# A change to a kernel

A Trainium2 kernel in raw Bass. Each change is traced through the code before it is run; then its result is given, and at the end why.

## The inputs

The reference program's inputs, by name, type and shape:

~~~text
x: float32 [128, 128, 256]
ctx_1024: float32 [128, 128, 256]
L0_xattn_ln1_g: float32 [256]
L0_xattn_ln1_b: float32 [256]
L0_xattn_ln2_g: float32 [256]
L0_xattn_ln2_b: float32 [256]
L0_xattn_ln3_g: float32 [256]
L0_xattn_ln3_b: float32 [256]
L0_xattn_a1_wq: float32 [256, 256]
L0_xattn_a1_wk: float32 [256, 256]
L0_xattn_a1_wv: float32 [256, 256]
L0_xattn_a1_wo: float32 [256, 256]
L0_xattn_a1_bo: float32 [256]
L0_xattn_a2_wq: float32 [256, 256]
L0_xattn_a2_wk: float32 [256, 256]
L0_xattn_a2_wv: float32 [256, 256]
L0_xattn_a2_wo: float32 [256, 256]
L0_xattn_a2_bo: float32 [256]
L0_xattn_ff_w1: float32 [256, 2048]
L0_xattn_ff_b1: float32 [2048]
L0_xattn_ff_w2: float32 [1024, 256]
L0_xattn_ff_b2: float32 [256]
L0_xattn_d_q1: float32 [1]
L0_xattn_d_k1: float32 [1]
L0_xattn_d_v1: float32 [1]
L0_xattn_d_w1: float32 [1]
L0_xattn_d_q2: float32 [1]
L0_xattn_d_k2: float32 [1]
L0_xattn_d_v2: float32 [1]
L0_xattn_d_w2: float32 [1]
~~~

## The kernel

This version passes the check below. Parts that the changes do not touch are left out, as marked.

~~~python
from contextlib import ExitStack
import concourse.bass as bass
from concourse import mybir
F32, F32R, BF16, F16 = mybir.dt.float32, mybir.dt.float32r, mybir.dt.bfloat16, mybir.dt.float16
I8, U8, U16, I32 = mybir.dt.int8, mybir.dt.uint8, mybir.dt.uint16, mybir.dt.int32
ALU = mybir.AluOpType
ACT = mybir.ActivationFunctionType
AX = mybir.AxisListType
P = 128
NB, D, H = 128, 256, 16
DH = D // H
C = D // P
GS = 4
TOK = GS * P
NG = NB // GS
FF = 4 * D
FB = FF // P
# ... lines 18 to 22 left out
JOBS = [
    [("ctxT", 0), ("ctxT", 1), ("down", 1)],
    [("k2", 0), ("wo2", 2)],
    [("k2", 1), ("v2", 0)],
    [("v2", 1), ("wo2", 3)],
    [("ln2T", 0), ("ln2T", 1), ("down", 2)],
    [("q2", 0), ("q2", 1), ("wo1", 0)],
    [("ln3T", 0), ("ln3T", 1), ("down", 3)],
    [("wo1", 1), ("gate", 0), ("gate", 1), ("gate", 2), ("gate", 3)],
    [("up", 0), ("up", 1), ("ln1T", 0), ("ln1T", 1)],
    [("wo1", 2), ("up", 2), ("up", 3)],
    [("q1", 0), ("q1", 1)],
    [("wo1", 3), ("gate", 4), ("gate", 5), ("gate", 6), ("gate", 7)],
    [("up", 4), ("up", 5), ("k1", 0)],
    [("k1", 1), ("up", 6)],
    [("up", 7), ("v1", 0), ("wo2", 0)],
    [("v1", 1), ("wo2", 1), ("down", 0)],
# ... lines 40 to 42 left out
SLOT = {job: n for n, job in enumerate(job for step in JOBS for job in step)}
def group_of(kind, arg):
    if kind in ("ln1T", "q1", "k1", "v1"):
        return 1
    if kind == "wo1":
        return 0
    if kind in ("ctxT", "k2", "v2", "ln2T", "q2"):
        return -1
    if kind == "wo2":
# ... lines 52 to 55 left out
class Iteration:
    def __init__(self, i, like):
        self.i, self.like = i, like
        self.jobs = {}
        for step in JOBS:
            for kind, arg in step:
                if 0 <= like + group_of(kind, arg) < NG:
                    self.jobs[kind, arg] = len(self.jobs)
    def has(self, offset):
        return 0 <= self.like + offset < NG
    def step_jobs(self, t):
        return [j for j in JOBS[t] if j in self.jobs]
    def jobs_before(self):
        first = min(self.like, FIRST_FULL)
        before = sum(len(Iteration(k, k).jobs) for k in range(-1, first))
        if self.like <= FIRST_FULL:
            return before
        full = len(Iteration(FIRST_FULL, FIRST_FULL).jobs)
        if self.like < NG - 1:
            return (self.i - FIRST_FULL) * full + before
        return (NG - 1 - FIRST_FULL) * full + before + sum(len(Iteration(k, k).jobs) for k in range(NG - 1, self.like))
    def job(self, kind, arg):
        return self.jobs_before() + self.jobs[kind, arg]
    def bank(self, kind, arg):
        return SLOT[kind, arg] % NL
    def uses(self, b):
        return sum(self.bank(*j) == b for j in self.jobs)
    def turn_of(self, kind, arg):
        return sum(self.bank(*j) == self.bank(kind, arg) for j in self.jobs if self.jobs[j] < self.jobs[kind, arg])
    def has_duo(self, t):
        return self.has(0) if t < STEPS // 2 else self.has(-1)
    def duo(self, t):
        if self.like == 0:
            return t
        if self.like == NG:
            return STEPS * (NG - 1) + t
        return self.i * STEPS + (t - STEPS // 2)
    def earlier(self):
        return Iteration(self.i - 1, self.like - 1)
    def ahead(self, t):
        return (self, t) if t < STEPS else (Iteration(self.i + 1, self.like + 1), t - STEPS)
    def back(self, t):
        return (self, t) if t >= 0 else (self.earlier(), t + STEPS)
def build(nc, a, out):
    ctx = ExitStack()
    with ctx:
        def sb(name, shape, dt):
            return ctx.enter_context(nc.sbuf_tensor(name, shape, dt))
        def sem(name):
            return ctx.enter_context(nc.semaphore(name))
        def split(name, shape):
            return sb(name + "_hi", shape, F32R), sb(name + "_lo", shape, F32R)
        W = {k: split(k, [P, C, D]) for k in ("q1", "k1", "v1", "q2", "k2", "v2")}
        W["w1"] = split("w1", [P, C, 2 * FF])
        WO = {k: sb(k, [P, C, D], F32) for k in ("wo1", "wo2")}
        W2 = sb("w2", [P, FB, D], F32)
        ln_g = sb("ln_g", [P, 3, C], F32)
        ln_b = sb("ln_b", [P, 3, C], F32)
        delta = sb("delta", [P, 8], F32)
        inv_delta = sb("inv_delta", [P, 8], F32)
        row_scale = sb("row_scale", [P, 6, C], F32)
        out_scale = sb("out_scale", [P, 2], F32)
        score_scale = sb("score_scale", [P, 2], F32)
        bias_row = sb("bias_row", [P, 3, D], F32)
        v1_bias = sb("v1_bias", [P, D], F32)
        qk_bias = sb("qk_bias", [P, 3, C], F32)
        ff_bias = sb("ff_bias", [P, 2 * FB], F32)
# ... lines 123 to 125 left out
        xin = sb("xin", [P, GS, D], F32)
        xr = sb("xr", [P, GS, D], F32)
        xa = sb("xa", [P, GS, D], F32)
        xb2 = sb("xb2", [P, GS, D], F32)
        x2 = sb("x2", [P, GS, D], F32)
        xb3 = sb("xb3", [P, GS, D], F32)
        h2 = sb("h2", [P, GS, D], F32)
        h3 = sb("h3", [P, GS, D], F32)
# ... lines 134 to 142 left out
        v8 = sb("v8", [P, 2, D], I8)
        qb = [sb(f"qb{s}", [P, C, TOK], BF16) for s in (1, 2)]
        km = [sb(f"km{s}", [P, C, 2, TOK], BF16) for s in (1, 2)]
        vp = [sb(f"vp{s}", [P, GS, 2, H // 2, 32], BF16) for s in (1, 2)]
        o = sb("o", [P, 2, C, P], F32)
        gelu = sb("gelu", [P, 4, TOK], F32)
        y = sb("y", [P, FB, TOK], F32)
        ex = sb("ex", [P, 2, 1024], F32)
        negmax = sb("negmax", [P, 2, 8], F32)
        shift = sb("shift", [P, 2, 8], F32)
        total = sb("total", [P, 2, 8], F32)
        inv_total = sb("inv_total", [P, 2, 8], F32)
        pn = sb("pn", [P, 2, 1024], U16)
        pt = sb("pt", [P, 2, 8, P], F16)
# ... lines 157 to 164 stand in the diff
        scores_done = sem("scores_done"); pv_done = sem("pv_done")
        max_done = sem("max_done"); shift_done = sem("shift_done"); exp_done = sem("exp_done")
        total_done = sem("total_done"); inv_done = sem("inv_done"); norm_done = sem("norm_done")
        pt_in = [sem(f"pt_in{r}") for r in range(2)]; o_done = sem("o_done")
        hi_done = {k: sem(f"{k}_hi") for k in ("ctxT", "ln1T", "ln2T", "ln3T")}
        bn_done = [sem(f"bn_done{s}") for s in (1, 2, 3)]
        mv_done = [sem(f"mv_done{s}") for s in (1, 2, 3)]
        eps_done = [sem(f"eps_done{s}") for s in (1, 2, 3)]
        rstd_done = [sem(f"rstd_done{s}") for s in (1, 2, 3)]
        norm_x = [sem(f"norm_x{s}") for s in (1, 2, 3)]
        qk_cast = [sem(f"qk_cast{s}") for s in (1, 2)]
        v_cast = [sem(f"v_cast{s}") for s in (1, 2)]
        xb1_done = sem("xb1_done"); xb2_done = sem("xb2_done")
        xb3_done = sem("xb3_done")
        w2_in = sem("w2_in")
        pool_waited = sem("pool_waited"); dve_waited = sem("dve_waited"); sp_waited = sem("sp_waited")
        x_v = a["x"].rearrange("(g b) s d -> g s b d", b=GS)
        ctx_v = a["ctx_1024"].rearrange("(g b) s d -> g s b d", b=GS)
        out_v = out.rearrange("(g b) s d -> g s b d", b=GS)
        def of_group(view, g):
            if isinstance(g, int):
                return view[g]
            return view[bass.ds(g, 1)].rearrange("o s b d -> (o s) b d")
        def wait(eng, s, value):
            if not isinstance(value, int) or value > 0:
                eng.wait_ge(s, value)
        def run(eng, body):
            for i in range(-1, FIRST_FULL):
                body(Iteration(i, i))
            with eng.Fori(FIRST_FULL, NG - 1) as i:
                body(Iteration(i, LOOP))
            for i in range(NG - 1, NG + 3):
                body(Iteration(i, i))
        def used_before(it, b):
            first = min(it.like, FIRST_FULL)
            before = sum(Iteration(k, k).uses(b) for k in range(-1, first))
            if it.like <= FIRST_FULL:
                return before
            full = Iteration(FIRST_FULL, FIRST_FULL).uses(b)
            if it.like < NG - 1:
                return (it.i - FIRST_FULL) * full + before
            return (NG - 1 - FIRST_FULL) * full + before + sum(Iteration(k, k).uses(b) for k in range(NG - 1, it.like))
        def wait_emptied(eng, it, kind, arg):
            b = it.bank(kind, arg)
            eng.wait_ge(emptied[b], used_before(it, b) + it.turn_of(kind, arg) + 1)
        def wait_bank(eng, it, kind, arg):
            b = it.bank(kind, arg)
            wait(eng, emptied[b], used_before(it, b) + it.turn_of(kind, arg))
        def wait_all_before(eng, it):
            for b in range(NL):
                wait(eng, emptied[b], used_before(it, b))
        def wait_x2(eng, it):
            wait_emptied(eng, it, "wo2", 3)
            if it.bank("wo2", 2) != it.bank("wo2", 3):
                wait_emptied(eng, it, "wo2", 2)
        def unit(it, t):
            if it.like == 0:
                return t // 2
            if it.like == NG:
                return (STEPS * (NG - 1) + t) // 2
            return it.i * (STEPS // 2) + (t - STEPS // 2) // 2
        def wo_unit(it, kind, s):
            if kind == "wo1":
                return it, 2 * s
            return (it, 8 + 2 * s) if s < 2 else (it.earlier(), 8 + 2 * s)
# ... lines 230 to 261 stand in the diff
                sp.sem_inc(sp_waited, 1)
                wait_emptied(sp, it, "down", 2 * s + 1)
                sp.sem_inc(sp_waited, 1)
                sp.dma_start(of_group(out_v, g)[:, 2 * s:2 * s + 2, :], xb3[:, 2 * s:2 * s + 2, :]).then_inc(out_done, 16)
            def turn(it, t):
                n, r = it.duo(t), t % 2
                sp.wait_ge(norm_done, n + 1)
                sp.sem_inc(sp_waited, 1)
                wait(sp, pv_done, n - 1)
                sp.sem_inc(sp_waited, 1)
                sp.dma_start_transpose(pt[:, r, :, :], pn[:, r, :].bitcast(F16)).then_inc(pt_in[r], 16)
            def body(it):
                i = it.i
                for t in range(STEPS):
# ... lines 276 to 282 stand in the diff
                    if t == 3 and it.has(-3):
                        store(it, i - 3, 0)
                    if t == 8 and it.has(-3):
                        store(it, i - 3, 1)
                    if t == 10 and it.has(0):
                        wait(sp, job_done, it.job("ln1T", 1) + 1 if it.has(1) else it.job("ctxT", 1) + 1)
                        sp.sem_inc(sp_waited, 1)
                        sp.dma_start(xin[:, :, :], of_group(ctx_v, i)).then_inc(ctx_in, 16)
                    if t == 13 and it.has(1):
                        if it.has(0):
                            wait_emptied(sp, it, "wo1", 3)
                            sp.sem_inc(sp_waited, 1)
                            wait_emptied(sp, it, "wo1", 2)
                        sp.sem_inc(sp_waited, 1)
                        sp.dma_start(xr[:, :, :], of_group(x_v, i + 1)).then_inc(xr_in, 16)
            run(sp, body)
# ... lines 299 to 331 stand in the diff
                last.then_inc(job_done, 1)
            def three_passes(dst, w, h, blocks, start_free=True):
                n = 0
                for c in range(blocks):
                    for x, y in ((0, 0), (0, 1), (1, 0)):
                        last = pe.matmul(dst, w(x, c), h(y, c), start=n == 0, stop=n == 3 * blocks - 1)
                        n += 1
                return last
            def feature_job(it, kind, arg, w, m, h):
                three_passes(L[it.bank(kind, arg)][:, :], lambda x, c: W[w][x][:, c, m * P:(m + 1) * P],
                             lambda y, c: h[y][:, c, :], C).then_inc(job_done, 1)
            def token_job(it, kind, arg, w, h, blocks):
                for s in range(2):
                    tok = slice((2 * arg + s) * P, (2 * arg + s + 1) * P)
                    last = three_passes(L[it.bank(kind, arg)][:, s * D:(s + 1) * D], lambda x, c: h[x][:, c, tok],
                                        lambda y, c: W[w][y][:, c, :], blocks)
                last.then_inc(job_done, 1)
            def whole_job(it, kind, arg, h, w, blocks):
                dst = L[it.bank(kind, arg)][:, 0:D]
                for c in range(blocks):
                    last = pe.matmul(dst, h(c), w(c), start=c == 0, stop=c == blocks - 1)
                last.then_inc(job_done, 1)
# ... lines 354 to 358 left out
            def job(it, kind, arg):
                i = it.i
                wait_bank(pe, it, kind, arg)
                if kind == "ctxT":
                    pe.wait_ge(ctx_in, (i - 1) * 16 + 16)
                    transposes(it, kind, arg, xin)
                elif kind == "ln1T":
                    pe.wait_ge(norm_x[0], i + 2)
                    transposes(it, kind, arg, xin)
                elif kind == "ln2T":
                    pe.wait_ge(norm_x[1], i)
                    transposes(it, kind, arg, h2)
                elif kind == "ln3T":
                    pe.wait_ge(norm_x[2], i - 1)
                    transposes(it, kind, arg, h3)
                elif kind in ("q1", "k1", "q2", "k2"):
                    wait_transposed(it, kind, arg, {"q1": "ln1T", "k1": "ln1T", "q2": "ln2T", "k2": "ctxT"}[kind])
                    feature_job(it, kind, arg, kind, arg, hq)
                elif kind in ("v1", "v2"):
                    wait_transposed(it, kind, arg, {"v1": "ln1T", "v2": "ctxT"}[kind])
                    token_job(it, kind, arg, kind, hq, C)
                elif kind in ("gate", "up"):
                    wait_transposed(it, kind, arg, "ln3T")
                    feature_job(it, kind, arg, "w1", arg + (FB if kind == "gate" else 0), hf)
                elif kind == "down":
                    if arg == 0:
                        wait_emptied(pe, it, "up", FB - 2)
                        wait_emptied(pe, it, "up", FB - 1)
                    tok = slice(arg * P, (arg + 1) * P)
                    whole_job(it, kind, arg, lambda c: y[:, c, tok], lambda c: W2[:, c, :], FB)
                else:
                    src, step = wo_unit(it, kind, arg)
                    pe.wait_ge(o_done, unit(src, step) + 1)
                    r = (step // 2) % 2
                    whole_job(it, kind, arg, lambda c: o[:, r, c, :], lambda c: WO[kind][:, c, :], C)
            def scores(it, t):
                n, att, s, hf_ = it.duo(t), t // 8, t // 2 % GS, t % 2
                wait(pe, exp_done, (n - 1) * 2)
                pe.wait_ge(qk_cast[att], (it.i - att + 1) * 4)
                for q in range(2):
                    p = 2 * hf_ + q
                    rows = slice(32 * p, 32 * p + 32)
                    for c in range(C):
                        last = pe.matmul(S[:, p, c * 256:(c + 1) * 256].rearrange("p (h k) -> p h k", h=2),
                                         qb[att][rows, c, s * P:(s + 1) * P], km[att][rows, c, :, s * P:(s + 1) * P],
                                         start=True, stop=True)
                last.then_inc(scores_done, 1)
            def pv(it, t):
                n, att, s, hf_, r = it.duo(t), t // 8, t // 2 % GS, t % 2, t % 2
                if hf_ == 0:
                    wait(pe, o_done, unit(it, t))
                    pe.wait_ge(v_cast[att], (it.i - att + 1) * 2)
                pe.wait_ge(pt_in[r], (unit(it, t) + 1) * 16)
                for q in range(2):
                    p = 2 * hf_ + q
                    for c in range(C):
                        for par in range(2):
                            last = pe.matmul(O[32 * p:32 * p + 32, c * P:(c + 1) * P],
                                             vp[att][:, s, par, 4 * c + p, :], pt[:, r, 4 * q + 2 * c + par, :],
# ... lines 418 to 423 stand in the diff
                        scores(f, ft)
                    b, bt = it.back(t - 2)
                    jobs = it.step_jobs(t)
                    head = 0 if t % 2 == 0 and jobs and jobs[0][0][:2] == "wo" else 1
                    for j in jobs[:head]:
                        job(it, *j)
                    tail = 3 if jobs and jobs[0][0].endswith("T") else 2
                    for j in jobs[head:tail]:
                        job(it, *j)
                    f, ft = it.ahead(t + 2)
                    if t % 2 == 0 and f.has_duo(ft):
# ... lines 435 to 447 stand in the diff
                n, r, att = it.duo(t), t % 2, t // 8
                if q == 0:
                    act.wait_ge(shift_done, n + 1)
                    wait(act, norm_done, n - 1)
                for h in range(4 * q, 4 * q + 4):
                    kw = {"accum_out": total[:, r, h:h + 1]} if q >= 2 - ACT_SUMS[t] else {}
                    last = act.activation(ex[:, r, h * P:(h + 1) * P], S[:, 2 * r + q, (h % 4) * P:(h % 4 + 1) * P],
                                          ACT.Exp, bias=shift[:, r, h:h + 1], scale=scale_reg[att], **kw)
                last.then_inc(exp_done, 1)
            def o_out(it, t):
                act.wait_ge(pv_done, it.duo(t) + 1)
                act.activation(o[:, t // 2 % 2, :, :].rearrange("p c n -> p (c n)"), O[:, 0:C * P],
                               ACT.Copy, scale=2.0 ** 24).then_inc(o_done, 1)
            def job(it, kind, arg):
                i, bank = it.i, it.bank(kind, arg)
                if kind in ("ctxT", "ln1T", "ln2T", "ln3T"):
                    act.wait_ge(job_done, it.job(kind, arg) + 1)
                    dst = hf_hi if kind == "ln3T" else hq_hi
                    act.activation(dst[:, arg, :], L[bank][:, :], ACT.Copy).then_inc(hi_done[kind], 1)
                elif kind in ("q1", "k1", "q2", "k2"):
# ... lines 468 to 471 left out
                    wait(act, qk_cast[st], g * 4 + k - 1)
                    col = {"q1": 0, "k1": 1, "q2": 2}.get(kind)
                    bias = 0.0 if col is None else qk_bias[:, col, arg:arg + 1]
                    act.activation(q8[:, st, k % 2, :], L[bank][:, :], ACT.Identity, bias=bias).then_inc(emptied[bank], 1)
                elif kind == "gate":
                    act.wait_ge(job_done, it.job(kind, arg) + 1)
                    act.activation(gelu[:, arg % 4, :], L[bank][:, :], ACT.Gelu,
                                   bias=ff_bias[:, FB + arg:FB + arg + 1]).then_inc(emptied[bank], 1)
            def ln_norm(st, dst, x, g):
                act.wait_ge(rstd_done[st], g + 1)
                for s in range(GS):
                    last = act.activation(dst[:, s, :], x[:, s, :], ACT.Identity, scale=rstd[:, st, s:s + 1],
                                          bias=offset[:, st, s:s + 1])
                last.then_inc(norm_x[st], 1)
            def layer_norms(it, t):
                i = it.i
                if t == 2 and it.has(-1):
                    ln_norm(1, h2, xa, i - 1)
                if t == 5 and it.has(-2):
                    ln_norm(2, h3, x2, i - 2)
                if t == 6 and it.has(1):
                    ln_norm(0, xin, xin, i + 1)
# ... lines 494 to 508 left out
                    layer_norms(it, t)
            run(act, body)
        @block.vector
        def _(dve):
            done = [0]
            def chain(ins):
                ins.then_inc(const_done, 1)
                done[0] += 1
                dve.wait_ge(const_done, done[0])
            chain(dve.memset(half_parity[:, 0:1], 0.0))
            chain(dve.memset(half_parity[:, 1:2], 1.0))
            for p in range(4):
                chain(dve.memset(half_parity[32 * p:32 * p + DH, 0:1], 1.0))
                chain(dve.memset(half_parity[32 * p:32 * p + DH, 1:2], 0.0))
# ... lines 523 to 531 stand in the diff
            for n, d in ((4, 5), (5, 6)):
                chain(dve.tensor_copy(row_scale[:, n, :], inv_delta[:, d:d + 1].to_broadcast([P, C])))
            for s in range(2):
# ... lines 535 to 542 stand in the diff
                    last = dve.tensor_scalar(src[:, c], src[:, c], col, None, ALU.mult)
                if scale:
# ... lines 545 to 579 stand in the diff
                n, r = it.duo(t), t % 2
                dve.wait_ge(scores_done, n + 1)
                wait(dve, exp_done, (n - 1) * 2)
                dve.tensor_reduce(negmax[:, r, :], heads(S[:, 2 * r:2 * r + 2, :].rearrange("p a n -> p (a n)")), AX.X, ALU.max,
                                  negate=True).then_inc(max_done, 1)
            def max_shift(it, t):
                n, r = it.duo(t), t % 2
                dve.wait_ge(max_done, n + 1)
                dve.tensor_scalar(shift[:, r, :], negmax[:, r, :], score_scale[:, t // 8:t // 8 + 1], None,
                                  ALU.mult).then_inc(shift_done, 1)
            def total_count(it, t):
                made = [k for k in range(STEPS) if ACT_SUMS[k] < 2]
                done = len([k for k in made if k <= t])
                half = len([k for k in made if k < STEPS // 2])
                if it.like == 0:
                    return done
                return it.i * len(made) - (len(made) - half) + done - (half if it.like == NG else 0)
            def row_sum(it, t):
# ... lines 598 to 600 left out
                if m:
                    dve.tensor_reduce(total[:, r, 0:m], heads(ex[:, r, 0:m * P]), AX.X, ALU.add).then_inc(total_done, 1)
            def sum_inverse(it, t):
# ... lines 604 to 606 left out
                wait(dve, norm_done, n - 1)
                dve.reciprocal(inv_total[:, r, :], total[:, r, :]).then_inc(inv_done, 1)
            def cast(it, kind, arg):
# ... lines 610 to 613 left out
                src = q8[:, st, k % 2, :]
                if kind[0] == "q":
                    dve.tensor_copy(qb[st][:, arg, :], src).then_inc(qk_cast[st], 1)
                else:
                    dve.tensor_scalar(km[st][:, arg, 0, :], src, half_parity[:, 0:1], None, ALU.mult)
                    dve.tensor_scalar(km[st][:, arg, 1, :], src, half_parity[:, 1:2], None,
                                      ALU.mult).then_inc(qk_cast[st], 1)
            def job(it, kind, arg):
                i, bank = it.i, it.bank(kind, arg)
                g = i + group_of(kind, arg)
                if kind in ("ctxT", "ln1T", "ln2T", "ln3T"):
                    dve.wait_ge(job_done, it.job(kind, arg) + 1)
                    dve.wait_ge(hi_done[kind], g * C + arg + 1)
                    hi, lo = (hf_hi, hf_lo) if kind == "ln3T" else (hq_hi, hq_lo)
                    dve.tensor_tensor(lo[:, arg, :], L[bank][:, :], hi[:, arg, :].bitcast(F32),
                                      ALU.subtract).then_inc(emptied[bank], 1)
                elif kind in ("v1", "v2"):
                    st = int(kind[1]) - 1
                    dve.wait_ge(job_done, it.job(kind, arg) + 1)
                    wait(dve, v_cast[0], v_casts(it, st, arg, 0))
                    wait(dve, v_cast[1], v_casts(it, st, arg, 1))
                    src = L[bank][:, :].rearrange("p (s n) -> p s n", s=2)
                    if st == 0:
                        dve.tensor_tensor(v8[:, :, :], src, v1_bias[:, :].unsqueeze(1).to_broadcast([P, 2, D]),
                                          ALU.add).then_inc(emptied[bank], 1)
                    else:
                        dve.tensor_copy(v8[:, :, :], src).then_inc(emptied[bank], 1)
                    wait_emptied(dve, it, kind, arg)
                    last_products(it, st)
                    for par in range(2):
                        v_in = v8[:, :, :].rearrange("p s (a h d) -> p s a h d", h=2, d=DH)[:, :, :, par, :]
                        v_out = vp[st][:, 2 * arg:2 * arg + 2, par, :, par * DH:(par + 1) * DH]
                        last = dve.tensor_copy(v_out, v_in)
                    last.then_inc(v_cast[st], 1)
                elif kind == "wo1":
                    dve.wait_ge(job_done, it.job(kind, arg) + 1)
                    dve.wait_ge(xb1_done, g + 1)
                    if arg == 0 and it.has(-1):
                        dve.wait_ge(xb2_done, i)
                    dve.tensor_tensor(xa[:, arg, :], L[bank][:, 0:D], xr[:, arg, :], ALU.add).then_inc(emptied[bank], 1)
                elif kind == "wo2":
                    dve.wait_ge(job_done, it.job(kind, arg) + 1)
                    dve.wait_ge(xb2_done, g + 1)
                    if arg == 0 and it.has(-2):
                        dve.wait_ge(xb3_done, i - 1)
                    dve.tensor_tensor(x2[:, arg, :], L[bank][:, 0:D], xb2[:, arg, :], ALU.add).then_inc(emptied[bank], 1)
                elif kind == "up":
                    dve.wait_ge(job_done, it.job(kind, arg) + 1)
                    wait_emptied(dve, it, "gate", arg)
                    dve.scalar_tensor_tensor(out=y[:, arg, :], in0=L[bank][:, :], scalar=ff_bias[:, arg:arg + 1],
                                             in1=gelu[:, arg % 4, :], op0=ALU.add, op1=ALU.mult).then_inc(emptied[bank], 1)
                elif kind == "down":
                    dve.wait_ge(job_done, it.job(kind, arg) + 1)
                    dve.wait_ge(xb3_done, g + 1)
                    dve.tensor_tensor(xb3[:, arg, :], L[bank][:, 0:D], xb3[:, arg, :], ALU.add).then_inc(emptied[bank], 1)
            def v_casts(it, st, arg, other):
                if other == st:
                    return (it.i + (1 if st == 0 else -1)) * 2 + arg
                if st == 0:
                    return it.i * 2 if it.has(-1) else 0
                return (it.i + 1) * 2 if it.has(0) else NG * 2
            def last_scores(it, st):
                if st == 0 and it.has(0):
                    dve.wait_ge(scores_done, it.duo(7) + 1)
                if st == 1 and it.earlier().has(-1):
                    dve.wait_ge(scores_done, it.earlier().duo(15) + 1)
            def last_products(it, st):
                if st == 0 and it.has(0):
                    dve.wait_ge(pv_done, it.duo(7) + 1)
                if st == 1 and it.earlier().has(-1):
                    dve.wait_ge(pv_done, it.earlier().duo(15) + 1)
            def ln_stats(it, st, x, g):
                for s in range(GS):
                    last = dve.bn_stats(bn[:, st, s, :], x[:, s, :])
                last.then_inc(bn_done[st], 1)
                dve.wait_ge(bn_done[st], g + 1)
                dve.sem_inc(dve_waited, 1)
                for s in range(GS):
                    last = dve.bn_aggr(mv[:, st, s, :], bn[:, st, s, :])
                last.then_inc(mv_done[st], 1)
            def late(it, t, kind, arg):
                jobs = it.step_jobs(t)
                n = len(jobs)
                while n > 0 and jobs[n - 1][0] in ("wo1", "wo2", "down") and jobs[n - 1] != ("wo2", 3):
                    n -= 1
                return (kind, arg) in jobs[n:]
            def layer_norms(it, t):
                i = it.i
                if t == 0 and it.has(-1):
                    wait_all_before(dve, it)
                    ln_stats(it, 1, xa, i - 1)
# ... lines 705 to 713 stand in the diff
                    if b1.has_duo(t1):
                        row_sum(b1, t1)
                    for j in b1.step_jobs(t1):
                        if late(b1, t1, *j):
                            job(b1, *j)
                    if b1.has_duo(t1):
                        sum_inverse(b1, t1)
                    f, ft = it.ahead(t + 1)
                    if f.has_duo(ft):
                        row_max(f, ft)
                    jobs = [j for j in it.step_jobs(t) if not late(it, t, *j)]
                    turns = 2 if jobs and jobs[0][0].endswith("T") else 0
                    if t % 2 and jobs and jobs[0][0] == "wo1":
                        turns = 1
                    for j in jobs[:turns]:
                        job(it, *j)
                    if f.has_duo(ft):
                        max_shift(f, ft)
                    for kind, arg in b1.step_jobs(t1):
                        if kind in ("q1", "k1", "q2", "k2"):
                            cast(b1, kind, arg)
# ... lines 735 to 740 stand in the diff
            pool.memset(ident_f[:, :], 0.0).then_inc(const_pool, 1)
# ... lines 742 to 748 stand in the diff
                wait(pool, pt_in[r], unit(it, t) * 16)
                pool.sem_inc(pool_waited, 1)
                low = pn[:, r, :].bitcast(U8).rearrange("p (h k b) -> p h k b", k=P, b=2)
                for h in range(8):
                    last = pool.tensor_scalar(low[:, h, :, 0], ex[:, r, h * P:(h + 1) * P],
                                              inv_total[:, r, h:h + 1], inv_delta[:, 4 * att + 3:4 * att + 4],
                                              ALU.mult, ALU.mult)
                last.then_inc(norm_done, 1)
            def ln_rstd(it, st, g):
                pool.wait_ge(mv_done[st], g + 1)
                wait(pool, norm_x[st], g)
                pool.sem_inc(pool_waited, 1)
                pool.tensor_scalar(neg_mean[:, st, :], mv[:, st, :, 0], -1.0, None, ALU.mult)
                pool.tensor_scalar(var_eps[:, st, :], mv[:, st, :, 1], EPS, None, ALU.add).then_inc(eps_done[st], 1)
# ... lines 763 to 765 left out
                pool.tensor_tensor(offset[:, st, :], neg_mean[:, st, :], rstd[:, st, :], ALU.mult).then_inc(rstd_done[st], 1)
            def with_bias(dst, src, n):
                return pool.tensor_tensor(dst[:, :, :], src[:, :, :], bias_row[:, n, :].unsqueeze(1).to_broadcast([P, GS, D]),
                                          ALU.add)
            def body(it):
                i = it.i
                for t in range(STEPS):
# ... lines 773 to 775 left out
                    if t == 1 and it.has(-1):
                        ln_rstd(it, 1, i - 1)
                    if t == 4 and it.has(-2):
                        ln_rstd(it, 2, i - 2)
                    if t == 4 and it.has(-1):
                        wait_all_before(pool, it)
                        if it.has(-2):
                            wait_x2(pool, it)
                        with_bias(xb2, xa, 1).then_inc(xb2_done, 1)
                    if t == 5 and it.has(1):
                        ln_rstd(it, 0, i + 1)
                    if t == 12 and it.has(-2):
# ... lines 788 to 790 left out
                    if t == 15 and it.has(1):
# ... lines 792 to 794 left out
_INS = ["x", "ctx_1024", "ln1_g", "ln1_b", "ln2_g", "ln2_b", "ln3_g", "ln3_b", "a1_wq", "a1_wk", "a1_wv", "a1_wo", "a1_bo",
        "a2_wq", "a2_wk", "a2_wv", "a2_wo", "a2_bo", "ff_w1", "ff_b1", "ff_w2", "ff_b2",
        "d_q1", "d_k1", "d_v1", "d_w1", "d_q2", "d_k2", "d_v2", "d_w2"]
def kernel(**inputs):
# ... lines 799 to 808 left out
    out = nc.dram_tensor("out", (NB, P, D), F32, kind="ExternalOutput").ap()
    build(nc, aps, out)
    return run_bass_kernel_spmd(nc, [arrays], core_ids=[0]).results[0]["out"]
~~~

## The check

Each version is built for the chip and then run in the instruction-level simulator with its race detector on. The run must end, and the outputs must be finite and agree with the reference within bounds. A version can fail by a data race, a semaphore race, a deadlock, NaN or inf, wrong values, a read of memory that it has not written, or a refusal by the build. The simulator fills memory that was never written with NaN and refuses most reads of bytes that still belong to an earlier tile.

## Change 1, to the kernel above

~~~diff
--- before.py
+++ after.py
@@ -157,8 +157,8 @@
         S = ctx.enter_context(nc.psum_tensor("S", [P, 4, 512], F32))
         O = ctx.enter_context(nc.psum_tensor("O", [P, 512], F32))
         L = [ctx.enter_context(nc.psum_tensor(f"L{b}", [P, 512], F32)) for b in range(NL)]
-        par_in = sem("par_in"); w_in = sem("w_in"); const_done = sem("const_done"); const_pool = sem("const_pool")
-        par_done = sem("par_done"); w_raw_used = sem("w_raw_used"); w_step = sem("w_step")
+        par_in = sem("par_in"); w_in = [sem(f"w_in{n}") for n in range(3)]; const_done = sem("const_done"); const_pool = sem("const_pool")
+        par_done = sem("par_done"); raw_done = sem("raw_done"); raw_read = sem("raw_read"); w_split = sem("w_split")
         x_in = sem("x_in"); ctx_in = sem("ctx_in"); xr_in = sem("xr_in"); out_done = sem("out_done")
         job_done = sem("job_done")
         emptied = [sem(f"emptied{b}") for b in range(NL)]
@@ -230,32 +230,26 @@
         def cast_order(kind, arg):
             return {"q1": 0, "k1": 2, "k2": 0, "q2": 2}[kind] + arg
         block = ctx.enter_context(nc.Block())
-        stage = ex[:, :, :].rearrange("p r n -> p (r n)")
+        stage = [ex[:, :, :].rearrange("p r n -> p (r n)"), gelu[:, :, :].rearrange("p r n -> p (r n)"),
+                 y[:, 0:4, :].rearrange("p r n -> p (r n)"), y[:, 4:8, :].rearrange("p r n -> p (r n)")]
+        bias_wide = h3[:, 0, 0:C * P].rearrange("p (c n) -> p c n", c=C)
+        PROJ = [("q1", "k1", "v1", "wo1"), ("q2", "k2", "v2", "wo2")]
         w_dram = {
             "q1": "a1_wq", "k1": "a1_wk", "v1": "a1_wv", "wo1": "a1_wo",
             "q2": "a2_wq", "k2": "a2_wk", "v2": "a2_wv", "wo2": "a2_wo",
         }
-        PIECES = [["q1", "k1", "v1", "wo1"], ["q2", "k2", "v2", "wo2"], ["w1", 0], ["w1", 1]]
         @block.sync
         def _(sp):
             sp.sem_inc(out_done, 16)
-            with nc.allow_non_contiguous_dma(reason="small parameters, once"):
-                for s in range(3):
-                    sp.dma_start(ln_g[:, s, :], a[f"ln{s + 1}_g"].rearrange("(c p) -> p c", p=P)).then_inc(par_in, 16)
-                    sp.dma_start(ln_b[:, s, :], a[f"ln{s + 1}_b"].rearrange("(c p) -> p c", p=P)).then_inc(par_in, 16)
-                for n, k in enumerate(("q1", "k1", "v1", "w1", "q2", "k2", "v2", "w2")):
-                    sp.dma_start(delta[:, n:n + 1], a[f"d_{k}"].rearrange("(o n) -> o n", o=1).to_broadcast([P, 1])).then_inc(par_in, 16)
-                for n, k in enumerate(("a1_bo", "a2_bo", "ff_b2")):
-                    sp.dma_start(bias_row[:, n, :], a[k].rearrange("(o n) -> o n", o=1).to_broadcast([P, D])).then_inc(par_in, 16)
-                sp.dma_start(ff_bias[:, :], a["ff_b1"].rearrange("(m p) -> p m", p=P)).then_inc(par_in, 16)
-            for n, piece in enumerate(PIECES):
-                wait(sp, w_step, n)
-                if piece[0] == "w1":
-                    sp.dma_start(stage, a["ff_w1"][piece[1] * P:(piece[1] + 1) * P, :]).then_inc(w_in, 64)
-                else:
-                    for j, k in enumerate(piece):
-                        sp.dma_start(stage[:, j * C * D:(j + 1) * C * D].rearrange("p (c n) -> p c n", c=C),
-                                     a[w_dram[k]].rearrange("(c p) n -> p c n", p=P)).then_inc(w_in, 16)
+            def load_proj(n):
+                for j, k in enumerate(PROJ[n]):
+                    sp.dma_start(stage[n][:, j * C * D:(j + 1) * C * D].rearrange("p (c n) -> p c n", c=C),
+                                 a[w_dram[k]].rearrange("(c p) n -> p c n", p=P)).then_inc(w_in[n], 16)
+            load_proj(0)
+            sp.dma_start(xin[:, :, :], of_group(x_v, 0)).then_inc(x_in, 16)
+            for c in range(C):
+                sp.dma_start(stage[2 + c], a["ff_w1"][c * P:(c + 1) * P, :]).then_inc(w_in[2], 16)
+            load_proj(1)
             sp.dma_start(W2[:, :, :], a["ff_w2"].rearrange("(f p) n -> p f n", p=P)).then_inc(w2_in, 16)
             def store(it, g, s):
                 wait_emptied(sp, it.earlier() if s == 0 else it, "down", 2 * s)
@@ -276,7 +270,7 @@
                     b, bt = it.back(t - 2)
                     if b.has_duo(bt):
                         turn(b, bt)
-                    if t == 1 and it.has(1):
+                    if t == 1 and it.has(1) and it.has(0):
                         wait(sp, job_done, it.job("ctxT", 1) + 1 if it.has(-1) else it.jobs_before())
                         sp.sem_inc(sp_waited, 1)
                         sp.dma_start(xin[:, :, :], of_group(x_v, i + 1)).then_inc(x_in, 16)
@@ -299,33 +293,31 @@
             sp.wait_ge(out_done, NG * 2 * 16 + 16)
         @block.tensor
         def _(pe):
-            bias_wide = gelu[:, 0, 0:C * P].rearrange("p (c n) -> p c n", c=C)
+            def raw_bias(dst, src, m, col, blocks):
+                for c in range(blocks):
+                    last = pe.matmul(dst, src[:, c * D + m * P:c * D + (m + 1) * P], col(c), start=c == 0, stop=c == blocks - 1)
+                return last
             pe.wait_ge(par_done, 1)
-            for n, piece in enumerate(PIECES):
-                pe.wait_ge(w_in, 64 * (n + 1))
-                if piece[0] == "q1":
-                    for j in range(2):
-                        for m in range(C):
-                            for c in range(C):
-                                pe.matmul(L[0][:, j * C + m:j * C + m + 1],
-                                          stage[:, (j * C + c) * D + m * P:(j * C + c) * D + (m + 1) * P],
-                                          ln_b[:, 0, c:c + 1], start=c == 0, stop=c == C - 1)
-                    for c in range(C):
-                        last = pe.matmul(L[1][:, 0:D], bias_wide[:, c, :], stage[:, (2 * C + c) * D:(2 * C + c + 1) * D],
-                                         start=c == 0, stop=c == C - 1)
-                elif piece[0] == "q2":
+            pe.wait_ge(w_in[0], 64)
+            for j in range(2):
+                for m in range(C):
+                    raw_bias(L[0][:, j * C + m:j * C + m + 1], stage[0][:, j * C * D:(j + 1) * C * D], m,
+                             lambda c: ln_b[:, 0, c:c + 1], C)
+            for c in range(C):
+                last = pe.matmul(L[1][:, 0:D], bias_wide[:, c, :], stage[0][:, (2 * C + c) * D:(2 * C + c + 1) * D],
+                                 start=c == 0, stop=c == C - 1)
+            last.then_inc(raw_done, 1)
+            pe.wait_ge(const_pool, 2)
+            def raw_products(t):
+                if t < C:
+                    pe.wait_ge(w_in[2], C * 16)
+                    for m in range(2 * FB):
+                        last = raw_bias(L[t][:, m:m + 1], stage[2 + t], m, lambda c: ln_b[:, 2, t:t + 1], 1)
+                else:
+                    pe.wait_ge(w_in[1], 64)
                     for m in range(C):
-                        for c in range(C):
-                            last = pe.matmul(L[0][:, 2 * C + m:2 * C + m + 1], stage[:, c * D + m * P:c * D + (m + 1) * P],
-                                             ln_b[:, 1, c:c + 1], start=c == 0, stop=c == C - 1)
-                elif piece[0] == "w1":
-                    c = piece[1]
-                    for m in range(2 * FB):
-                        last = pe.matmul(O[:, c * 2 * FB + m:c * 2 * FB + m + 1], stage[:, m * P:(m + 1) * P],
-                                         ln_b[:, 2, c:c + 1], start=True, stop=True)
-                last.then_inc(w_raw_used, 1)
-            pe.wait_ge(w_step, len(PIECES))
-            pe.wait_ge(w2_in, 16)
+                        last = raw_bias(L[t][:, m:m + 1], stage[1], m, lambda c: ln_b[:, 1, c:c + 1], C)
+                last.then_inc(raw_done, 1)
             def transposes(it, kind, c, src):
                 for s in range(GS):
                     last = pe.transpose(L[it.bank(kind, c)][:, s * P:(s + 1) * P], src[:, s, c * P:(c + 1) * P], ident_f[:, :])
@@ -418,6 +410,12 @@
                                              start=par == 0, stop=par == 1, skip_group_check=True)
                 last.then_inc(pv_done, 1)
             def body(it):
+                if it.like == -1:
+                    pe.wait_ge(w_split, 1)
+                if it.like == 1:
+                    pe.wait_ge(w_split, 2)
+                if it.like == 2:
+                    pe.wait_ge(w2_in, 16)
                 for t in range(STEPS):
                     f, ft = it.ahead(t + 1)
                     if t % 2 == 0 and f.has_duo(ft):
@@ -435,13 +433,26 @@
                         scores(f, ft)
                     for j in jobs[tail:]:
                         job(it, *j)
+                    if it.like == 0 and t < 3:
+                        raw_products(t)
+                    if it.like == 0 and t == 3:
+                        pe.wait_ge(raw_read, 1)
                     if b.has_duo(bt):
                         pv(b, bt)
             run(pe, body)
         @block.scalar
         def _(act):
             scale_reg = [act.alloc_register(f"score_scale{s}") for s in (1, 2)]
-            act.wait_ge(par_done, 1)
+            with nc.allow_non_contiguous_dma(reason="small parameters, once"):
+                for s in range(3):
+                    act.dma_start(ln_g[:, s, :], a[f"ln{s + 1}_g"].rearrange("(c p) -> p c", p=P)).then_inc(par_in, 16)
+                    act.dma_start(ln_b[:, s, :], a[f"ln{s + 1}_b"].rearrange("(c p) -> p c", p=P)).then_inc(par_in, 16)
+                for n, k in enumerate(("q1", "k1", "v1", "w1", "q2", "k2", "v2", "w2")):
+                    act.dma_start(delta[:, n:n + 1], a[f"d_{k}"].rearrange("(o n) -> o n", o=1).to_broadcast([P, 1])).then_inc(par_in, 16)
+                for n, k in enumerate(("a1_bo", "a2_bo", "ff_b2")):
+                    act.dma_start(bias_row[:, n, :], a[k].rearrange("(o n) -> o n", o=1).to_broadcast([P, D])).then_inc(par_in, 16)
+                act.dma_start(ff_bias[:, :], a["ff_b1"].rearrange("(m p) -> p m", p=P)).then_inc(par_in, 16)
+            act.wait_ge(par_done, 2)
             for s in range(2):
                 act.reg_load(scale_reg[s], score_scale[0:1, s:s + 1].bitcast(I32))
             def exps(it, t, q):
@@ -523,9 +534,11 @@
             chain(dve.memset(minus_half[:, :], -0.5))
             for s in range(2):
                 chain(dve.memset(vp[s][:, :, :, :, :], 0.0))
+            dve.memset(pn[:, :, :], 0).then_inc(const_done, 1)
+            done[0] += 1
             dve.wait_ge(par_in, 16 * 18)
-            bias_wide = gelu[:, 0, 0:C * P].rearrange("p (c n) -> p c n", c=C)
-            chain(dve.tensor_copy(bias_wide, ln_b[:, 0, :].unsqueeze(2).to_broadcast([P, C, P])))
+            dve.wait_ge(const_done, done[0])
+            dve.tensor_copy(bias_wide, ln_b[:, 0, :].unsqueeze(2).to_broadcast([P, C, P])).then_inc(par_done, 1)
             chain(dve.reciprocal(inv_delta[:, :], delta[:, :]))
             for n, (stg, d) in enumerate(((0, 0), (0, 1), (0, 2), (1, 4))):
                 chain(dve.tensor_scalar(row_scale[:, n, :], ln_g[:, stg, :], inv_delta[:, d:d + 1], None, ALU.mult))
@@ -535,8 +548,7 @@
                 chain(dve.tensor_tensor(out_scale[:, s:s + 1], delta[:, 4 * s + 3:4 * s + 4], delta[:, 4 * s + 2:4 * s + 3], ALU.mult))
                 chain(dve.tensor_scalar(score_scale[:, s:s + 1], delta[:, 4 * s:4 * s + 1], delta[:, 4 * s + 1:4 * s + 2], SCALE,
                                         ALU.mult, ALU.mult))
-            dve.wait_ge(const_pool, 2)
-            dve.memset(pn[:, :, :], 0).then_inc(par_done, 1)
+            dve.sem_inc(par_done, 1)
             def split_weight(name, src, sel, scale):
                 hi, lo = W[name]
                 for c, col in scale:
@@ -545,35 +557,40 @@
                     chain(last)
                 chain(dve.tensor_copy(sel(hi), src))
                 return dve.tensor_tensor(sel(lo), src, sel(hi).bitcast(F32), ALU.subtract)
-            used = 0
-            for n, piece in enumerate(PIECES):
-                dve.wait_ge(w_in, 64 * (n + 1))
-                used += 1
-                dve.wait_ge(w_raw_used, used)
-                if n == 0:
-                    chain(dve.tensor_scalar(v1_bias[:, :], L[1][:, 0:D], inv_delta[:, 2:3], None, ALU.mult))
-                    for j in range(2):
-                        chain(dve.tensor_scalar(qk_bias[:, j, :], L[0][:, j * C:(j + 1) * C], inv_delta[:, j:j + 1], None, ALU.mult))
-                if n == 1:
-                    chain(dve.tensor_scalar(qk_bias[:, 2, :], L[0][:, 2 * C:3 * C], inv_delta[:, 4:5], None, ALU.mult))
-                if n == 3:
+            def split_proj(n, j):
+                k = PROJ[n][j]
+                src = stage[n][:, j * C * D:(j + 1) * C * D].rearrange("p (c n) -> p c n", c=C)
+                if k[0] == "w":
+                    return dve.tensor_scalar(WO[k][:, :, :], src, out_scale[:, n:n + 1], None, ALU.mult)
+                rs = ("q1", "k1", "v1", "q2", "k2", "v2").index(k)
+                return split_weight(k, src, lambda x: x[:, :, :], [(c, row_scale[:, rs, c:c + 1]) for c in range(C)])
+            def split_first():
+                dve.wait_ge(raw_done, 1)
+                chain(dve.tensor_scalar(v1_bias[:, :], L[1][:, 0:D], inv_delta[:, 2:3], None, ALU.mult))
+                for j in range(2):
+                    chain(dve.tensor_scalar(qk_bias[:, j, :], L[0][:, j * C:(j + 1) * C], inv_delta[:, j:j + 1], None, ALU.mult))
+                for j in range(4):
+                    last = split_proj(0, j)
+                last.then_inc(w_split, 1)
+            def split_rest(t):
+                if t == 3:
+                    dve.wait_ge(raw_done, 1 + 3)
                     for c in range(C):
-                        chain(dve.tensor_tensor(ff_bias[:, :], O[:, c * 2 * FB:(c + 1) * 2 * FB], ff_bias[:, :], ALU.add))
-                if piece[0] == "w1":
-                    c = piece[1]
-                    last = split_weight("w1", stage.rearrange("p (c n) -> p c n", c=1), lambda x: x[:, c:c + 1, :],
-                                 [(0, ln_g[:, 2, c:c + 1])])
-                else:
-                    for j, k in enumerate(piece):
-                        src = stage[:, j * C * D:(j + 1) * C * D].rearrange("p (c n) -> p c n", c=C)
-                        if k[0] == "w":
-                            last = dve.tensor_scalar(WO[k][:, :, :], src, out_scale[:, n:n + 1], None, ALU.mult)
-                        else:
-                            rs = ("q1", "k1", "v1", "q2", "k2", "v2").index(k)
-                            cols = [(c, row_scale[:, rs, c:c + 1]) for c in range(C)]
-                            last = split_weight(k, src, lambda x: x[:, :, :], cols)
-                last.then_inc(w_step, 1)
-                dve.wait_ge(w_step, n + 1)
+                        chain(dve.tensor_tensor(ff_bias[:, :], L[c][:, 0:2 * FB], ff_bias[:, :], ALU.add))
+                    dve.tensor_scalar(qk_bias[:, 2, :], L[2][:, 0:C], inv_delta[:, 4:5], None, ALU.mult).then_inc(raw_read, 1)
+                if 3 <= t < 9:
+                    c, n = (t - 3) // 3, (t - 3) % 3
+                    hi, lo = W["w1"]
+                    if n == 0:
+                        chain(dve.tensor_scalar(stage[2 + c], stage[2 + c], ln_g[:, 2, c:c + 1], None, ALU.mult))
+                    elif n == 1:
+                        chain(dve.tensor_copy(hi[:, c, :], stage[2 + c]))
+                    else:
+                        dve.tensor_tensor(lo[:, c, :], stage[2 + c], hi[:, c, :].bitcast(F32), ALU.subtract)
+                if 9 <= t < 13:
+                    last = split_proj(1, t - 9)
+                    if t == 12:
+                        last.then_inc(w_split, 1)
             def heads(ap):
                 return ap.rearrange("p (h k) -> p h k", k=P)
             def row_max(it, t):
@@ -705,9 +722,11 @@
                 if t == 3 and it.has(-2):
                     wait_x2(dve, it)
                     ln_stats(it, 2, x2, i - 2)
-                if t == 4 and it.has(1):
+                if t == 4 and it.has(1) and it.has(0):
                     dve.wait_ge(x_in, (i + 2) * 16)
                     ln_stats(it, 0, xin, i + 1)
+                if it.like == 0:
+                    split_rest(t)
             def body(it):
                 for t in range(STEPS):
                     b1, t1 = it.back(t - 1)
@@ -735,6 +754,9 @@
                     for j in jobs[turns:]:
                         job(it, *j)
                     layer_norms(it, t)
+            dve.wait_ge(x_in, 16)
+            ln_stats(Iteration(-1, -1), 0, xin, 0)
+            split_first()
             run(dve, body)
         @block.gpsimd
         def _(pool):
@@ -742,7 +764,7 @@
             pool.wait_ge(const_pool, 1)
             pool.affine_select(out=ident_f[:, :], in_=ident_f[:, :], compare_op=ALU.not_equal, fill=1.0, base=0,
                                pattern=[[-1, P]], channel_multiplier=1).then_inc(const_pool, 1)
-            pool.wait_ge(par_done, 1)
+            pool.wait_ge(par_done, 2)
             def normalise(it, t):
                 n, r, att = it.duo(t), t % 2, t // 8
                 pool.wait_ge(inv_done, n + 1)
~~~

### Trace

1. Hunks, in order.
 - Semaphores: `w_in` becomes three. `raw_done`, `raw_read` and `w_split` replace `w_raw_used` and `w_step`.
 - Stages: `stage[0]`=`ex`, `stage[1]`=`gelu`, `stage[2]` and `stage[3]` are the halves of `y`. `bias_wide` moves to `h3`. SP loads proj 0, x group 0, w1 and proj 1, then W2.
 - SP body: the x load at t=1 is skipped for iteration -1.
 - PE: preamble products go to `L[0]` and `L[1]`. `raw_products` writes `L[0..2]` during iteration 0. New waits cover `w_split`, `w2_in` and `raw_read`.
 - ACT: issues the 18 parameter DMAs and waits `par_done` 2.
 - DVE: `pn` memset moves earlier. `par_done` is incremented twice. Splitting becomes `split_first` and `split_rest`. The `ln_stats` of group 0 moves ahead of `run`.
 - Pool: waits `par_done` 2.

2. Sizes. `ex` holds 2*1024, `gelu` holds 4*512 and each half of `y` holds 4*512 words, all 2048. One projection piece is 4*C*D = 2048 and one w1 row is 2*FF = 2048. `bias_wide` needs C*P = 256, and `h3[:, 0, :]` has D = 256. All fit, and no tensor is added.

3. DMA counts. Proj loads are four times 16 on `w_in[0]` and on `w_in[1]`, waited at 64. The w1 loads are twice 16, waited at `C * 16` = 32. Each wait is for the full total, which the Trainium skill's DMA page requires. Parameters: 6 + 8 + 3 + 1 = 18, and DVE waits `16 * 18`. Closed.

4. Can `par_done` ≥ 1 on PE be met by the wrong increment? The first comes from the `bias_wide` copy, the second from `dve.sem_inc(par_done, 1)`. Between them are many `chain` calls, each waiting for the completion of a DVE instruction queued behind the copy. The Trainium skill's PSUM page calls the VectorE queue strict FIFO, so the copy's increment comes first. `ln_b` reaches PE through `par_in`, then DVE, then `par_done`. ACT and Pool wait for 2, after `score_scale`, `inv_delta` and the `pn` memset. Closed.

5. The identity. PE now waits `const_pool` 2 itself before any transpose. DVE drops that wait, and its printed code does not read `ident_f`. Closed.

6. Group 0 of x. SP loads it with `x_in` reaching 16; DVE waits 16 and runs `ln_stats` with g=0, whose `bn_done[0]` wait is 1. In iteration -1, `it.has(0)` is false, so neither load nor statistics repeats. In iteration 0 the load gives 32 and DVE waits (0+2)*16 = 32. Pool's `ln_rstd(it, 0, 0)` waits `mv_done[0]` 1. Counts agree.

7. `split_first`. DVE waits `raw_done` 1, PE's last preamble product. That implies `w_in[0]`. It reads `L[0]`, `L[1]` and `ex`, then the wo1 scale increments `w_split`. PE enters iteration -1 after `w_split` 1, so jobs reusing L and the scores that lead to writes of `ex` are ordered behind it. Closed.

8. Stage lifetimes later. `gelu` and `y` are first written by jobs of group -2, hence in iteration 2, and `split_rest` ends at t=12 of iteration 0. PE waits `w_split` 2 at iteration 1, before k2 or ctxT jobs of group -1. `W["w1"]` is finished before that increment in DVE order. `h3` is first written by ACT in iteration 2. W2 is first used by `down` 0 in iteration 2, behind `w2_in` 16. Closed.

9. Does `raw_read` deadlock? PE produces `raw_done` 2, 3, 4 at t=0, 1, 2. DVE waits 4 at the end of t=3. To reach it DVE needs the scores of duo 4, which PE issues at t=2 before `raw_products(2)`. It also needs `sum_inverse` of duo 2, which waits `norm_done` 1; that does not need `pv` of duo 1. PE then passes `raw_read` before `pv(1)`. No cycle.

10. Are the L banks free when `raw_products` writes them? S takes four banks and O one, so of eight banks three remain. `L[2]` is used, so NL = 3, although its defining line is left out. Slots of the jobs present in iteration -1 (group 1) are: ln1T 25, 26; q1 30, 31; k1 39, 40; v1 43, 45. Modulo 3 the banks are 1, 2, 0, 1, 0, 1, 1, 0. The last user of `L[0]` is therefore `("v1", 1)` at step 15. `L[1]` ends with `("v1", 0)` and `L[2]` with `("ln1T", 1)`.

11. An ordinary job calls `wait_bank(pe, it, kind, arg)`. `raw_products` does not. Its only wait at t=0 is `pe.wait_ge(w_in[2], C * 16)`, a DMA count that says nothing about DVE. Iteration 0 has no job in steps 0 to 4 (the first is wo1 0 at step 5), so no other bank wait precedes it.

12. Could a wait in the scores cover it? At t=0 PE issues scores of duo 1, with `qk_cast[0]` ≥ 4, and duo 2, with `exp_done` ≥ (2-1)*2 = 2. The fourth cast is k1 1, done by DVE at t=14, before both v1 jobs finish. `exp_done` 2 means both exp halves of duo 0, which need `shift_done` 1.

13. DVE order at t=15 of iteration -1: `row_max(f, ft)` for duo 0; `jobs` = [v1 1], `turns` = 0; `max_shift(f, ft)` increments `shift_done`; casts; then `for j in jobs[turns:]` runs v1 1. That job reads `L[0]` through `src` and increments `emptied[0]` only afterwards. So ACT can finish the exps and let PE go on while the v1 1 read is still pending. No `pv` runs at t=0, since `b` is step 14 of iteration -1 and has no duo.

14. So PE's `raw_bias(L[0][:, m:m + 1], ...)` with m from 0 to 15 overwrites columns 0 to 15 of `L[0]`, which DVE still has to read into `v8`. No edge runs from that read to this write. In time the eight exps may give DVE room, but that is only timing. The Trainium skill's PSUM page also makes a simultaneous TensorE write and VectorE access of one bank and quadrant a collision.

15. The other two banks. `L[1]`: v1 0 is emptied at DVE t=14, ahead of `row_max` of duo 0, so `exp_done` 2 covers it. `L[2]`: ln1T 1 is emptied before q1 runs, which `wait_transposed` appears to cover (body left out); the later k1 casts cover it too. After `raw_products`, the next jobs are behind `raw_read` 1, the last DVE read. Both clean.

16. Weighing: sizes, counts, stage lifetimes and the possible cycle all close. The one fault left is the unguarded overwrite of `L[0]` at t=0 of iteration 0. It is missing in program structure on every schedule, so a detector that follows semaphore order should report it even where the finite result would be right. The forecast is a data race between PE's raw product write and DVE's v1 1 read.

Verdict before the run: it fails with a data race (chance of passing: 13 in 100).

### Result

The version failed with a data race.

~~~text
PsumBankConflict: PSUM bank conflict (core 0): PE WRITE(L0) and the earlier DVE READ(L0) both use PSUM bank 5, partitions 0-31, and nothing orders them: the earlier instruction is DVE instruction #64 and engine PE is only synchronized with DVE instructions through #63.
Prior Instruction I-5557 : DVE TensorTensor wait:S[v_cast1]>=1 out=[dt.int8@v8_set:[[512, 128], [1, 512]]] in=[dt.float32@L0_set:[[512, 128], [1, 512]], dt.float32@v1_bias_set:[[256, 128], [0, 2], [1, 256]]] op=AluOpType.add  update:S[emptied0]++1
Current Instruction I-763 :  PE Matmult wait:S[w_in2]>=32 out=[dt.float32@L0_set:[[512, 128], [1, 1]]] in=[dt.float32@ln_b_set+4:[[6, 128], [1, 1]], dt.float32@y_set:[[4096, 128], [1, 128]]] start_tensor_calc=True stop_tensor_calc=True tile_size=(128, 128) tile_position=(0, 0) 
~~~

## Trying a fix

Steps 10 to 14 found it. DVE #64, I-5557, is their v1 1 read of `L0`, PSUM bank 5; PE's I-763, the first raw product, waits only for `w_in2` 32, leaving PE synchronized through #63. Each raw product needs its bank's `emptied` count from iteration -1.

~~~diff
--- before.py
+++ after.py
@@ -435,4 +435,5 @@
                         job(it, *j)
                     if it.like == 0 and t < 3:
+                        wait(pe, emptied[t], used_before(it, t))
                         raw_products(t)
                     if it.like == 0 and t == 3:
~~~

For iteration 0, `used_before` counts exactly iteration -1's uses of each bank, and the reading instruction itself makes the last increment, so I-5557 precedes the overwrite. The same wait covers `L[1]` and `L[2]` explicitly. DVE reaches v1 1 needing only scores of duo 0 and jobs already issued, so no cycle appears. The remaining risk is a later fault in the moved splits or in left-out lines, hidden because the run stopped here. Chance of passing: 86 in 100.

The patched version passed the check.

The passing run confirms the cure: bank 0's count includes v1 1's read, and the patched version was not run on a chip. Only the first raw product "needs" its wait; step 15 has `L[1]` and `L[2]` ordered already. The forecast's "only" is false: DVE also has `dve.wait_ge(hi_done[kind], ...)`, hence ACT work. That product can no longer overlap v1 1's read; the raw products stay in iteration 0.

## Why change 1 failed

The deciding rule is that of the PSUM page cited in step 14: guard PSUM by bank and quadrant with semaphores. Before the change, the `L` products were made in the preamble, before `run`, and `w_step` held PE until DVE had read them. A chip has no such order either: a late read would collide, or take raw sums for v1 data. Whether the exps' time hides it there was not run.

The trace in hindsight. The forecast was right, and steps 10 to 14 decided it. Step 8 takes the group of gate, up and down from left-out lines, step 9 assumes the left-out order of ACT's body, and step 15 takes the first of its two covers for `L[2]` from the left-out `wait_transposed`; the second, the k1 casts, follows from the printed DVE order. The patched version keeps all that code and adds only an `emptied` wait before each raw product; in iteration -1 the counts are 3, 4 and 1 for banks 0, 1 and 2. Its pass closes the count, lifetime and deadlock doubts in the simulator.

To carry over. When one-time preamble matmuls are moved into a running pipeline and borrow its PSUM banks, check that each is ordered after the bank's last reader, as the bank-free wait of the ordinary jobs would order it. A wait for a DMA count that says nothing about the reader's engine, or a tie to that engine just before its last read, does not cover that read.
